# A change to a kernel

A Trainium2 kernel in raw Bass. Each change is traced through the code before it is run; then its result is given, and at the end why.

## The kernel

This version passes the check below. Parts that the changes do not touch are left out, as marked.

~~~python
from contextlib import ExitStack
import numpy as np
import concourse.bass as bass
from concourse import mybir
F32 = mybir.dt.float32
F32R = mybir.dt.float32r
U32 = mybir.dt.uint32
ACT = mybir.ActivationFunctionType
ALU = mybir.AluOpType
AX_X = mybir.AxisListType.X
P = 128
NB, NLAT, MMAX, NLON = 64, 256, 257, 512
TILES = NLAT // P
CH = NLON // P
EPS = 1e-5
GM = 8
GROUPS = (MMAX - 1) // GM
RING1 = 4
ROW = 40
OUT_LO, OUT_W = 128, 32
FAR = 1048576.0
HALF = NLON // 2
Q = NLON // 4
RE_EVEN, IM_EVEN, RE_ODD, IM_ODD = (0, Q + 1), (Q + 1, 2 * Q), (2 * Q, 3 * Q), (3 * Q, 4 * Q)
DFT_COLS = IM_ODD[1]
MID = 5
WCOLS = 2 * P
TJ = 8
MAGIC = 12582912.0
def wait(eng, sem, value):
    if isinstance(value, int) and value <= 0:
        return
    eng.wait_ge(sem, value)
class OnChip:
    def __init__(self, nc, ctx):
        def sb(name, shape, dt=F32):
            return ctx.enter_context(nc.sbuf_tensor(name, shape, dt))
        self.dft = sb("dft", [P, DFT_COLS])
        self.Khi = sb("Khi", [P, CH, NLON], F32R)
        self.Klo = sb("Klo", [P, CH, NLON], F32R)
# ... lines 41 to 45 left out
        self.bias = sb("bias", [P, 1])
        self.rows = sb("rows", [P, TILES])
        self.Whi = sb("Whi", [P, MID, WCOLS], F32R)
        self.Wlo = sb("Wlo", [P, MID, WCOLS], F32R)
        self.W5 = sb("W5", [P, MID, P + 32])
        self.W1 = sb("W1", [64, 4, P], F32R)
        self.W7 = sb("W7", [P, P + 32])
        self.fb = sb("fb", [P, 13])
        self.sel = sb("sel", [64, 2])
        self.iota = sb("iota", [P, 16])
        self.count_i = sb("count_i", [P, 1], U32)
        self.dc = sb("dc", [NB, NLAT])
def stage1_spectrum(nc, const, xs_in, pct_in, se_in, K_in, W1_in, Wm_in, others, spec, recs):
    with ExitStack() as ctx:
        def sb(name, shape, dt=F32):
            return ctx.enter_context(nc.sbuf_tensor(name, shape, dt))
        def sem(name):
            return ctx.enter_context(nc.semaphore(name))
        xg = sb("xg", [P, RING1, GM * 2, P])
        pg = sb("pg", [P, RING1, GM * 2, NLAT])
        cg = sb("cg", [P, 2, GM * 2, P])
        se = sb("se", [P, MMAX * 2])
        stage = sb("stage", [P, 2, GM, NLAT])
        rec0 = sb("rec0", [P, 8, ROW])
        Kf = sb("Kf", [P, CH, NLON])
        Wf = sb("Wf", [P, MID, WCOLS])
        W1f = sb("W1f", [64, 4, P])
        W1h = sb("W1h", [64, 4, P], F32R)
        bank = [ctx.enter_context(nc.psum_tensor(f"s1b{i}", [P, 2, NLAT], F32)) for i in range(8)]
        se_loaded = sem("se_loaded")
        loaded = [sem(f"s1_loaded{i}") for i in range(RING1)]
        scaled = sem("s1_scaled")
        summed = sem("s1_summed")
        copied = sem("s1_copied")
        stored = [sem(f"s1_stored{i}") for i in range(2)]
        const_loaded = sem("const_loaded")
        const_hi = sem("const_hi")
        const_lo = sem("const_lo")
        rec_filled = sem("rec_filled")
        rec_stored = sem("rec_stored")
        block = ctx.enter_context(nc.Block())
        @block.sync
        def _(sp):
            def load(g, b):
                sp.dma_start(xg[:, b], xs_in[:, bass.ds(g * GM * 2, GM * 2), :]).then_inc(loaded[b], 16)
                sp.dma_start(pg[:, b], pct_in[:, bass.ds(g * GM * 2, GM * 2), :]).then_inc(loaded[b], 16)
            sp.dma_start(se[:, :], se_in).then_inc(se_loaded, 16)
            for b in range(RING1):
                load(b, b)
                if b == 1:
                    for dst, src in ((Kf[:, :, :], K_in), (Wf[:, :, :], Wm_in), (W1f[:, :, :], W1_in), *others):
                        sp.dma_start(dst, src).then_inc(const_loaded, 16)
            with nc.sync.Fori(RING1, GROUPS - RING1 + 1, RING1) as g0:
                for b in range(RING1):
                    sp.wait_ge(summed, g0 + (b - RING1 + 1))
                    load(g0 + b, b)
            sp.wait_ge(summed, GROUPS - RING1 + 1)
            sp.dma_start(xg[:, 0, 0:2], xs_in[:, GROUPS * GM * 2:, :]).then_inc(loaded[0], 16)
            sp.dma_start(pg[:, 0, 0:2], pct_in[:, GROUPS * GM * 2:, :]).then_inc(loaded[0], 16)
        @block.vector
        def _(dve):
            def scale(g, b):
                wait(dve, summed, g - 1)
                nc.vector.tensor_tensor(
                    cg[:, b % 2], xg[:, b], se_view(g), ALU.mult).then_inc(scaled, 1)
            def se_view(g):
                v = se[:, bass.ds(g * GM * 2, GM * 2)]
                return v.unsqueeze(2).to_broadcast([P, GM * 2, P])
            def split_weights():
                dve.wait_ge(const_loaded, 16 * (3 + len(others)))
                dve.wait_ge(const_hi, 3)
                for lo, full, hi in ((const.Klo, Kf, const.Khi), (const.Wlo, Wf, const.Whi), (W1f, W1f, W1h)):
                    nc.vector.tensor_tensor(lo[:, :, :], full[:, :, :], hi[:, :, :].bitcast(F32),
                                            ALU.subtract).then_inc(const_lo, 1)
                dve.wait_ge(const_lo, 3)
                nc.vector.tensor_scalar(W1f[:, :, :], W1f[:, :, :], const.sel[:, 1:2], None, ALU.mult).then_inc(const_lo, 1)
                dve.wait_ge(const_lo, 4)
                nc.vector.scalar_tensor_tensor(
                    out=const.W1[:, :, :].rearrange("p a b -> p (a b)"),
                    in0=W1h[:, :, :].bitcast(F32).rearrange("p a b -> p (a b)"), scalar=const.sel[:, 0:1],
                    in1=W1f[:, :, :].rearrange("p a b -> p (a b)"), op0=ALU.mult, op1=ALU.add).then_inc(const_lo, 1)
            nc.vector.memset(rec0[:, :, 1:ROW], 0.0).then_inc(rec_filled, 1)
            nc.vector.memset(rec0[:, :, 0:1], FAR).then_inc(rec_filled, 1)
            dve.wait_ge(se_loaded, 16)
            for b in range(RING1):
                dve.wait_ge(loaded[b], 32)
                scale(b, b)
                if b == 1:
                    split_weights()
            dve.wait_ge(const_lo, 5)
            with nc.vector.Fori(RING1, GROUPS - RING1 + 1, RING1) as g0:
                for b in range(RING1):
                    dve.wait_ge(loaded[b], g0 * (32 // RING1) + 32)
                    scale(g0 + b, b)
            dve.wait_ge(loaded[0], 32 * (GROUPS // RING1 + 1))
            dve.wait_ge(summed, GROUPS - 1)
            nc.vector.tensor_tensor(
                cg[:, 0, 0:2], xg[:, 0, 0:2],
                se[:, GROUPS * GM * 2:].unsqueeze(2).to_broadcast([P, 2, P]), ALU.mult).then_inc(scaled, 1)
        @block.tensor
        def _(pe):
            def multiply(g, b):
                pe.wait_ge(scaled, g + 1)
                wait(pe, copied, (g - 1) * 4)
                for m in range(GM):
                    for h in range(2):
                        last = nc.tensor.matmul(bank[(b % 2) * 4 + m // 2][:, m % 2, :],
                                                cg[:, b % 2, m * 2 + h, :], pg[:, b, m * 2 + h, :],
                                                start=(h == 0), stop=(h == 1))
                last.then_inc(summed, 1)
            for b in range(RING1):
                multiply(b, b)
            with nc.tensor.Fori(RING1, GROUPS - RING1 + 1, RING1) as g0:
                for b in range(RING1):
                    multiply(g0 + b, b)
            pe.wait_ge(scaled, GROUPS + 1)
            pe.wait_ge(copied, (GROUPS - 1) * 4)
            for h in range(2):
                last = nc.tensor.matmul(bank[0][:, 0, :], cg[:, 0, h, :], pg[:, 0, h, :],
                                        start=(h == 0), stop=(h == 1))
            last.then_inc(summed, 1)
        @block.scalar
        def _(act):
            def copy_out(g, b):
                act.wait_ge(summed, g + 1)
                if isinstance(g, int):
                    wait(act, stored[b % 2], 32 * (g // 2))
                else:
                    act.wait_ge(stored[b % 2], g * 16 - 16 * (b % 2))
                if isinstance(g, int) and g == 0:
                    nc.scalar.copy(const.dc[:, :], bank[0][0:NB, 0, :])
                for j in range(4):
                    nc.scalar.copy(stage[:, b % 2, 2 * j:2 * j + 2, :],
                                   bank[(b % 2) * 4 + j][:, :, :]).then_inc(copied, 1)
                act.wait_ge(copied, g * 4 + 4)
                for c in range(2):
                    act.dma_start(spec[:, bass.ds(g * GM + c * NLAT, GM), :],
                                  stage[c * NB:(c + 1) * NB, b % 2]).then_inc(stored[b % 2], 16)
            for b in range(RING1):
                copy_out(b, b)
                if b == 0:
                    act.wait_ge(const_loaded, 16 * (3 + len(others)))
                    for hi, full in ((const.Khi, Kf), (const.Whi, Wf), (W1h, W1f)):
                        nc.scalar.copy(hi[:, :, :], full[:, :, :]).then_inc(const_hi, 1)
            with nc.scalar.Fori(RING1, GROUPS - RING1 + 1, RING1) as g0:
                for b in range(RING1):
                    copy_out(g0 + b, b)
            act.wait_ge(summed, GROUPS + 1)
            act.wait_ge(stored[0], 32 * (GROUPS // 2))
            nc.scalar.copy(stage[:, 0, 0, :], bank[0][:, 0, :]).then_inc(copied, 1)
            act.wait_ge(copied, GROUPS * 4 + 1)
            act.dma_start(spec[:, 0, :], stage[0:NB, 0, 0, :]).then_inc(stored[0], 16)
            act.wait_ge(stored[0], 32 * (GROUPS // 2) + 16)
            act.wait_ge(stored[1], 32 * (GROUPS // 2))
        @block.gpsimd
        def _(pool):
            pool.wait_ge(rec_filled, 2)
            view = recs.rearrange("(p q r) w -> p q r w", p=P, r=8)
            for q in range(NB * NLAT // (P * 8)):
                pool.dma_start(view[:, q], rec0[:, :, :]).then_inc(rec_stored, 16)
            pool.wait_ge(rec_stored, 16 * (NB * NLAT // (P * 8)))
def stage2_blocks(nc, const, spec, recs, out):
    with ExitStack() as ctx:
        def sb(name, shape, dt=F32):
            return ctx.enter_context(nc.sbuf_tensor(name, shape, dt))
        def sem(name):
            return ctx.enter_context(nc.semaphore(name))
        dft, Khi, Klo, band, w16 = const.dft, const.Khi, const.Klo, const.band, const.w16
        tri, ident, temp, bias, rows = const.tri, const.ident, const.temp, const.bias, const.rows
# ... lines 215 to 260 left out
        ps_dft = [ctx.enter_context(nc.psum_tensor(f"ps_dft{i}", [P, NLON], F32)) for i in range(2)]
        ps_kx = [ctx.enter_context(nc.psum_tensor(f"ps_kx{i}", [P, NLON], F32)) for i in range(2)]
        ps_av = [ctx.enter_context(nc.psum_tensor(f"ps_av{i}", [P, NLON], F32)) for i in range(2)]
        ps_l = ctx.enter_context(nc.psum_tensor("ps_l", [P, TILES, NLAT], F32))
        ps_pT = ctx.enter_context(nc.psum_tensor("ps_pT", [P, TILES, NLAT], F32))
        consts_set = sem("consts_set")
        pe_dcT = sem("pe_dcT")
# ... lines 268 to 315 left out
        block = ctx.enter_context(nc.Block())
        FIRST, LAST = -2, NB + 2
        LOOP = (7, NB - 5)
        def settled(eng):
            eng.nop(nofuse=True)
        def slots(eng, slot):
            for i in range(FIRST, LOOP[0]):
                slot(i, i % 4, lambda n: 0 <= n < NB)
            with eng.Fori(LOOP[0], LOOP[1] - 3, 4) as i0:
                for u in range(4):
                    slot(i0 + u, (LOOP[0] + u) % 4, lambda n: True)
            for i in range(LOOP[1], LAST + 1):
                slot(i, i % 4, lambda n: 0 <= n < NB)
        @block.sync
        def _(sp):
            def load(n, k):
                sp.dma_start(xt[:, k].rearrange("p (h q) w -> p h (q w)", h=2),
                             spec[n].rearrange("(h p q) w -> p h (q w)", h=2, q=2)).then_inc(x_loaded[k], 16)
            for n in range(4):
                load(n, n)
            def slot(i, k, has):
                if has(i + 6):
                    sp.wait_ge(pe_dft, (i + 2) * 2 + 2)
                    load(i + 6, (k + 2) % 4)
                if has(i - 2):
                    sp.wait_ge(act_out, (i - 2) * 2 + 2)
                    sp.dma_start(out[i - 2].rearrange("(t p) w -> p t w", p=P),
                                 o[:, k % 2]).then_inc(out_stored[k % 2], 16)
            for i in range(FIRST, LOOP[0]):
                slot(i, i % 4, lambda n: 0 <= n < NB)
            with nc.sync.Fori(LOOP[0], LOOP[1] - 7, 4) as i0:
                for u in range(4):
                    slot(i0 + u, (LOOP[0] + u) % 4, lambda n: True)
            for i in range(LOOP[1] - 4, LAST + 1):
                slot(i, i % 4, lambda n: 0 <= n < NB)
            sp.wait_ge(out_stored[0], 16 * NB // 2)
            sp.wait_ge(out_stored[1], 16 * NB // 2)
        @block.tensor
        def _(pe):
# ... lines 355 to 361 left out
            def keys(i, k):
                pe.wait_ge(dve_xTlo, i * 2 + 2)
                pe.wait_ge(act_xThi, i * 2 + 2)
                for b in range(2):
                    for e in (2 * b, 2 * b + 1):
                        last = product3(ps_kx[b][:, (e % 2) * NLAT:(e % 2 + 1) * NLAT],
                                        [(Khi[:, d, e * P:(e + 1) * P], Klo[:, d, e * P:(e + 1) * P],
                                          xThi[:, k % 2, d, :], xTlo[:, k % 2, d, :]) for d in range(CH)])
                    last.then_inc(pe_key, 1)
            def probs_T(n):
                pe.wait_ge(act_exp, n * 2 + 2)
                wait(pe, dve_pTlo, n)
                for t in range(TILES):
                    for s in range(TILES):
                        last = nc.tensor.transpose(ps_pT[:, s, t * P:(t + 1) * P],
                                                   pr[:, t, s * P:(s + 1) * P], ident[:, :])
                last.then_inc(pe_pT, 1)
            def inverse_dft(n, k):
                pe.wait_ge(x_loaded[k], n * 4 + (16 - 4 * k))
                for t in range(TILES):
                    wait(pe, dve_eo, (n - 1) * 4 + 2 * t + 2)
                    for src, cols in ((0, RE_EVEN), (2, IM_EVEN), (1, RE_ODD), (3, IM_ODD)):
                        last = nc.tensor.matmul(ps_dft[t][:, cols[0]:cols[1]], xt[:, k, src, t * P:(t + 1) * P],
                                                dft[:, cols[0]:cols[1]], start=True, stop=True)
                    last.then_inc(pe_dft, 1)
            def attend(n, k):
                pe.wait_ge(act_pThi, n + 1)
# ... lines 389 to 421 left out
            def slot(i, k, has):
                if has(i):
                    keys(i, k)
                if has(i - 3):
                    rank(i - 3, (k + 1) % 4)
                if has(i - 1):
                    probs_T(i - 1)
                if has(i + 2):
                    inverse_dft(i + 2, (k + 2) % 4)
                if has(i + 1):
                    x_T(i + 1, (k + 1) % 4)
                if has(i - 1):
                    attend(i - 1, (k + 3) % 4)
                if has(i):
                    logits(i, k)
# ... lines 437 to 443 left out
        def _(act):
            def slot(i, k, has):
                if has(i - 1):
                    act.wait_ge(pe_logit, i)
                    wait(act, pool_l, i - 1)
                    nc.scalar.activation(th[:, :, :], ps_l[:, :, :], ACT.Tanh,
                                         bias=bias[:, 0:1]).then_inc(act_tanh, 1)
                    act.wait_ge(pool_nmx, i)
                    wait(act, pe_pT, i - 1)
                    wait(act, dve_rsum, i - 3)
                    for t in range(TILES):
                        nc.scalar.activation(pr[:, t, :], lg[:, t, :], ACT.Exp, bias=nmx[:, t:t + 1],
                                             accum_out=ssum[:, (k + 1) % 2, t:t + 1]).then_inc(act_exp, 1)
                if has(i):
                    for b in range(2):
                        act.wait_ge(pe_key, i * 2 + b + 1)
                        wait(act, pe_logit, i)
                        nc.scalar.copy(keyhi[:, 2 * b:2 * b + 2, :].rearrange("p e w -> p (e w)"),
                                       ps_kx[b][:, :]).then_inc(act_keyhi, 1)
                if has(i - 3):
                    n = i - 3
                    act.wait_ge(pe_rank, n + 1)
                    wait(act, pool_idx, (n - 1) * 3)
                    nc.scalar.copy(pos[:, (k + 1) % 2, :], ps_l[:, 0, 0:3]).then_inc(act_pos, 1)
                if has(i - 1):
                    act.wait_ge(pe_pT, i)
                    wait(act, pe_av, (i - 1) * 2)
                    nc.scalar.copy(pThi[:, :, :], ps_pT[:, :, :]).then_inc(act_pThi, 1)
                if has(i + 1):
                    n = i + 1
                    act.wait_ge(dve_xn, n * 2 + 2)
                    wait(act, pe_av, (n - 3) * 2)
                    nc.scalar.copy(xnhi[:, (k + 1) % 4], xn[:, (k + 1) % 2]).then_inc(act_xnhi, 1)
                if has(i + 2):
                    n = i + 2
                    for t in range(TILES):
                        act.wait_ge(pe_dft, n * 2 + t + 1)
                        wait(act, dve_eo, (n - 1) * 4 + 2 * t + 2)
                        nc.scalar.copy(od[:, t, :], ps_dft[t][:, HALF:NLON]).then_inc(act_od, 1)
                if has(i + 1):
                    n = i + 1
                    for t in range(TILES):
                        act.wait_ge(pe_xT, n * 2 + t + 1)
                        wait(act, pe_logit, n - 1)
                        nc.scalar.copy(xThi[:, (k + 1) % 2, :, t * P:(t + 1) * P],
                                       ps_kx[t][:, :].rearrange("p (d w) -> p d w", d=CH)).then_inc(act_xThi, 1)
                if has(i - 2):
                    n = i - 2
                    act.wait_ge(pool_sc2, n * 3 + 3)
                    act.wait_ge(dve_h2, n * 2 + 2)
                    wait(act, pool_rec, (n - 1) * 4)
                    if isinstance(n, int):
                        wait(act, out_stored[k % 2], 16 * (n // 2))
                    else:
                        act.wait_ge(out_stored[k % 2], n * 8 - 8 * (k % 2))
                    for t in range(TILES):
                        nc.scalar.activation(o[:, k % 2, t], h2[:, k % 2, t], ACT.Identity,
                                             bias=sh2[:, k % 2, t:t + 1],
                                             scale=sc2[:, k % 2, t:t + 1]).then_inc(act_out, 1)
            slots(nc.scalar, slot)
# ... lines 504 to 636 left out
        def _(pool):
            def slot(i, k, has):
# ... lines 639 to 670 left out
                if has(i - 3):
# ... lines 672 to 681 left out
                    pool.wait_ge(pool_idx, n * 3 + 1)
                    nc.gpsimd.tensor_tensor(fidx[:, :], pos[:, r2, 0:2], nom[:, :], ALU.add).then_inc(pool_idx, 1)
                    pool.wait_ge(pool_idx, n * 3 + 2)
                    settled(pool)
                    nc.gpsimd.tensor_copy(idx[:, r4, :], fidx[:, :]).then_inc(pool_idx, 1)
                    nc.gpsimd.tensor_copy(rec[:, r4, :, 0], rows[:, :]).then_inc(pool_rec, 1)
                    nc.gpsimd.tensor_copy(rec[:, r4, :, 1:5],
                                          v4[:, r2, :].rearrange("p (t g) -> p t g", t=TILES)).then_inc(pool_rec, 1)
# ... lines 690 to 703 left out
                if has(i - 2):
                    n, r2 = i - 2, k % 2
                    pool.wait_ge(dve_mv2, n * 2 + 2)
                    settled(pool)
                    nc.gpsimd.tensor_scalar(ve[:, 1, :], mv2[:, r2, :, 1], EPS, None, ALU.add).then_inc(pool_ve, 1)
                    pool.wait_ge(pool_ve, n + 1 + (min(n + 4, NB) if isinstance(n, int) else n + 4))
                    nc.gpsimd.tensor_tensor(rstd2[:, r2, :], ve[:, 1, :], mhalf[:, :], ALU.pow).then_inc(pool_rstd2, 1)
                    pool.wait_ge(pool_rstd2, n + 1)
                    wait(pool, act_out, (n - 1) * 2)
                    settled(pool)
                    nc.gpsimd.tensor_scalar(sc2[:, r2, :], rstd2[:, r2, :], 1.0, None, ALU.add).then_inc(pool_sc2, 1)
                    nc.gpsimd.tensor_tensor(off[:, :], mv2[:, r2, :, 0], rstd2[:, r2, :], ALU.mult).then_inc(pool_sc2, 1)
                    pool.wait_ge(pool_sc2, n * 3 + 2)
                    nc.gpsimd.tensor_tensor(sh2[:, r2, :], dcT[:, :, bass.ds(n, 1)].rearrange("p t o -> p (t o)"), off[:, :],
                                            ALU.subtract).then_inc(pool_sc2, 1)
            pool.wait_ge(consts_set, 5)
            pool.wait_ge(dcT_set, 1)
            slots(nc.gpsimd, slot)
# ... lines 722 to 724 left out
def stage3_ffn(nc, const, recs, out):
    with ExitStack() as ctx:
        def sb(name, shape, dt=F32):
            return ctx.enter_context(nc.sbuf_tensor(name, shape, dt))
        def sem(name):
            return ctx.enter_context(nc.semaphore(name))
        Whi, Wlo, W5, W1, W7, fb, ident = const.Whi, const.Wlo, const.W5, const.W1, const.W7, const.fb, const.ident
# ... lines 732 to 744 left out
        ps_main = [ctx.enter_context(nc.psum_tensor(f"ps_main{i}", [P, 512], F32)) for i in range(5)]
        ps_x = [ctx.enter_context(nc.psum_tensor(f"ps_x{i}", [P, 512], F32)) for i in range(2)]
        ps_y = ctx.enter_context(nc.psum_tensor("ps_y", [P, 512], F32))
        start = sem("ffn_start")
        rec_loaded = [sem(f"rec_loaded{i}") for i in range(2)]
# ... lines 750 to 766 left out
        block = ctx.enter_context(nc.Block())
        LAYERS = MID + 1
        TOK = TJ * P
        STEPS = NB * NLAT // TOK
        TILES5 = 5
        DVE_HI, ACT_HI = (0, 2, 4), (1, 3)
        def steps(eng, ahead, body):
            count = eng.value_load(const.count_i[0:1, 0:1], min_val=0, max_val=NB * NLAT)
            with eng.If(count > 0):
                ahead()
            with eng.Fori(0, STEPS, 2) as s0:
                for u in range(2):
                    s = s0 + u
                    with eng.If(count > s * TOK):
                        body(s, u, lambda: eng.If(count > (s + 1) * TOK))
        @block.sync
        def _(sp):
            def load(s, u):
                sp.dma_start(rt[:, u], recs[bass.ds(s * TOK, TOK), :]
                             .rearrange("(p j) w -> p j w", p=P)).then_inc(rec_loaded[u], 16)
            def load_in_range(s, u):
                load(nc.s_assert_within(s, 0, STEPS - 1), u)
            def body(s, u, coming):
                with coming():
                    sp.wait_ge(rec_used, s + 1)
                    sp.nop(nofuse=True)
                    load_in_range(s + 1, 1 - u)
            sp.wait_ge(start, 2)
            steps(nc.sync, lambda: load(0, 0), body)
        @block.vector
        def _(dve):
# ... lines 798 to 822 left out
            def split(s, L):
                for g in range(TILES5):
                    split_tile(s, L, g)
            def results(s, u):
                r = rt[:, u]
                dve.wait_ge(pe_yT, s + 1)
                nc.vector.tensor_scalar(res[:, 0].rearrange("p (q a c) -> p q a c", q=2, a=2),
                                        ps_x[0][:, 0:2 * TJ].rearrange("p (c q a) -> p q a c", q=2, a=2),
                                        fb[:, 12:13], -1.0, ALU.add, ALU.max).then_inc(dve_res, 1)
                dve.wait_ge(dve_res, s * 4 + 1)
                nc.vector.tensor_scalar(res[:, 1], res[:, 0], 16.0, MAGIC, ALU.min, ALU.add).then_inc(dve_res, 1)
                dve.wait_ge(dve_res, s * 4 + 2)
                nc.vector.tensor_scalar(res[:, 2], res[:, 1], -MAGIC, 0.0, ALU.add, ALU.max).then_inc(dve_res, 1)
                dve.wait_ge(dve_res, s * 4 + 3)
                nc.vector.tensor_scalar(res[:, 3], res[:, 2], 15.0, None, ALU.min).then_inc(dve_res, 1)
                dve.wait_ge(dve_res, s * 4 + 4)
                nc.vector.tensor_tensor(hot[:, :, :], const.iota[:, :].unsqueeze(1).to_broadcast([P, 2 * TJ, 16]),
                                        res[:, 3].unsqueeze(2).to_broadcast([P, 2 * TJ, 16]), ALU.is_equal).then_inc(dve_hot, 1)
                dve.wait_ge(dve_hot, s + 1)
                dve.wait_ge(oc_free, s + 1)
# ... lines 843 to 847 left out
            def first():
                features(0, 0)
                split(0, 0)
# ... lines 851 to 862 left out
            dve.wait_ge(start, 2)
            steps(nc.vector, first, body)
        @block.scalar
        def _(act):
            def round_in(s):
                act.wait_ge(feat_T, s + 1)
                for a in range(2):
                    nc.scalar.copy(xin[:, a * 512:(a + 1) * 512], ps_x[a][0:64, :]).then_inc(xin_made, 1)
            def relu(s, L):
                for g in range(TILES5):
                    act.wait_ge(pe_layer, s * (TILES5 * LAYERS) + (TILES5 * L + g + 1))
                    col = (L if g < 4 else 6 + L)
                    nc.scalar.activation(act_f[:, L % 2, g], ps_main[g][:, :], ACT.Relu,
                                         bias=fb[:, col:col + 1]).then_inc(act_relu, 1)
                    if L < LAYERS - 1 and g in ACT_HI:
                        nc.scalar.activation(act_hi[:, L % 2, g], ps_main[g][:, :], ACT.Relu,
                                             bias=fb[:, col:col + 1]).then_inc(act_hi_made, 1)
            def first():
                round_in(0)
                relu(0, 0)
            def body(s, u, coming):
                for L in range(1, LAYERS - 2):
                    relu(s, L)
                with coming():
                    round_in(s + 1)
                for L in range(LAYERS - 2, LAYERS):
                    relu(s, L)
                with coming():
                    relu(s + 1, 0)
                act.wait_ge(pe_y, s + 1)
                nc.scalar.copy(y[:, :], ps_y[:, :]).then_inc(act_y, 1)
            steps(nc.scalar, first, body)
        @block.tensor
        def _(pe):
            def features_T(s):
                pe.wait_ge(feat_made, s * 5 + 5)
                pe.nop(nofuse=True)
                for j in range(TJ):
                    last = nc.tensor.transpose(ps_x[j // 4][0:64, (j % 4) * P:(j % 4 + 1) * P], feat[:, j, :], ident[:, :])
                last.then_inc(feat_T, 1)
            def first_layer(s):
                pe.wait_ge(xin_made, s * 2 + 2)
                for g in range(4):
                    wait(pe, act_relu, s * (TILES5 * LAYERS) - 4 + g)
                    nc.tensor.matmul(ps_main[g][:, :], W1[:, g // 2, :], xin[:, (g % 2) * 512:(g % 2 + 1) * 512],
                                     start=True, stop=True).then_inc(pe_layer, 1)
                wait(pe, act_relu, s * (TILES5 * LAYERS))
                for a in range(2):
                    last = nc.tensor.matmul(ps_main[4][:, :], W1[:, 2 + a, :], xin[:, a * 512:(a + 1) * 512],
                                            start=(a == 0), stop=(a == 1))
                last.then_inc(pe_layer, 1)
            def layer(s, L):
                w, src = L - 1, (L - 1) % 2
                def product(out_ap, cols, g, start, stop):
                    nc.tensor.matmul(out_ap, Whi[:, w, cols], act_hi[:, src, g], start=start, stop=False)
                    nc.tensor.matmul(out_ap, Whi[:, w, cols], act_lo[:, src, g], start=False, stop=False)
                    return nc.tensor.matmul(out_ap, Wlo[:, w, cols], act_hi[:, src, g], start=False, stop=stop)
                def split_ready(g):
                    pe.wait_ge(dve_lo, s * (TILES5 * MID) + (TILES5 * w + g + 1))
                def main(g, start):
                    split_ready(g)
                    return product(ps_main[g][:, :], slice(0, P), g, start, not start)
                def main_from_rest(g, stop):
                    at = slice(32 * g, 32 * g + 32)
                    return nc.tensor.matmul(ps_main[g][:, :], W5[at, w, 0:P], act_f[at, src, 4],
                                            start=not stop, stop=stop)
                def rest_from_main(g):
                    nc.tensor.matmul(ps_main[4][32 * g:32 * g + 32, :], W5[:, w, P:P + 32], act_f[:, src, g],
                                     start=True, stop=False)
# ... lines 932 to 944 left out
            def last_layer(s):
                src = (LAYERS - 1) % 2
                pe.wait_ge(act_relu, s * (TILES5 * LAYERS) + TILES5 * LAYERS)
                for g in range(4):
                    nc.tensor.matmul(ps_y[32 * g:32 * g + 32, :], W7[:, 0:32], act_f[:, src, g],
                                     start=True, stop=False)
                nc.tensor.matmul(ps_y[:, :], W7[:, 32:32 + P], act_f[:, src, 4],
                                 start=False, stop=True).then_inc(pe_y, 1)
            def results_T(s):
                pe.wait_ge(act_y, s + 1)
                for c in range(4):
                    last = nc.tensor.matmul(ps_x[0][:, c * 4:c * 4 + 4], y[:, c * P:(c + 1) * P], ident[:, 0:P:32],
                                            start=True, stop=True)
                last.then_inc(pe_yT, 1)
            def first():
                features_T(0)
                first_layer(0)
# ... lines 962 to 971 left out
            steps(nc.tensor, first, body)
        @block.gpsimd
        def _(pool):
            out_rows = out.rearrange("n k (g w) -> (n k g) w", w=OUT_W)
            def body(s, u, coming):
                pool.wait_ge(rec_used, s + 2)
                pool.nop(nofuse=True)
                for j in range(TJ):
                    nc.gpsimd.indirect_dma_start(
                        out=out_rows, out_offset=bass.IndirectOffsetOnAxis(ap=dest[:, j:j + 1], axis=0),
                        in_=oc[:, j, :], in_offset=None, bounds_check=NB * NLAT * (NLON // OUT_W) - 1,
                        oob_is_err=False).then_inc(scattered, 16)
                pool.wait_ge(scattered, s * (16 * TJ) + 16 * TJ)
                pool.sem_inc(oc_free, 1)
            nc.gpsimd.memset(oc[:, :, :], 0.0).then_inc(oc_free, 1)
            steps(nc.gpsimd, lambda: pool.nop(), body)
def build(nc, xs, pct, se, K, temp, bias, W1, Wm, W5, W7, fb, dft, band, w16, row, tri, ident, sel, iota, out):
    ctx = ExitStack()
    with ctx:
        spec = nc.dram_tensor("spec", (NB, 2 * NLAT, NLAT), F32, kind="Internal").ap()
        recs = nc.dram_tensor("recs", (NB * NLAT, ROW), F32, kind="Internal").ap()
        const = OnChip(nc, ctx)
        others = [(const.dft[:, :], dft), (const.band[:, :, :], band), (const.w16[:, :], w16), (const.tri[:, :], tri),
                  (const.ident[:, :], ident), (const.temp[:, :], temp.to_broadcast([P, 1])),
                  (const.bias[:, :], bias.to_broadcast([P, 1])), (const.rows[:, :], row), (const.W5[:, :, :], W5), (const.W7[:, :], W7),
                  (const.fb[:, :], fb), (const.sel[:, :], sel), (const.iota[:, :], iota)]
        stage1_spectrum(nc, const, xs, pct, se, K, W1, Wm, others, spec, recs)
        stage2_blocks(nc, const, spec, recs, out)
        stage3_ffn(nc, const, recs, out)
def constants():
    p = np.arange(P)[:, None].astype(np.float64)
    dft = np.zeros((P, DFT_COLS))
    def angle(odd, j):
        return 2 * np.pi * np.mod((2 * p + odd) * j[None, :], NLON) / NLON
    j = np.arange(Q + 1)
    jq = np.where(j[:Q] == 0, Q, j[:Q])
    dft[:, slice(*RE_EVEN)] = 2.0 * np.cos(angle(0, j))
    dft[0, slice(*RE_EVEN)] = np.cos(np.pi * j)
    dft[:, slice(*IM_EVEN)] = -2.0 * np.sin(angle(0, j[1:Q]))
    dft[:, slice(*RE_ODD)] = 2.0 * np.cos(angle(1, j[:Q]))
    dft[:, slice(*IM_ODD)] = -2.0 * np.sin(angle(1, jq))
    q = np.arange(NLAT)[:, None]
    t = np.arange(NLAT)[None, :]
    inside = (q - 6 <= t) & (t < q + 6)
    band = np.where(inside, 0.0, -10000.0).reshape(TILES, P, NLAT).transpose(1, 0, 2)
    w16 = np.tile(16.0 - np.arange(16), 4)[None, :].repeat(P, 0)
    row = (np.arange(TILES)[None, :] * P + np.arange(P)[:, None]) * 16.0 + OUT_LO // OUT_W
    tri = (np.arange(P)[:, None] < np.arange(P)[None, :])
    sel = np.zeros((64, 2))
    for at in (0, 32):
        sel[at:at + 4, 0] = 1.0
        sel[at + 4:at + 7, 1] = 1.0
    iota = np.arange(16)[None, :].repeat(P, 0)
    f = lambda a: np.ascontiguousarray(a, dtype=np.float32)
    return dict(dft=f(dft), band=f(band), w16=f(w16), row=f(row), tri=f(tri), ident=f(np.eye(P)),
                sel=f(sel), iota=f(iota))
def ffn_layout(W, b):
    T = W.transpose(0, 2, 1)
    W1 = np.zeros((64, 4, P), W.dtype)
# ... lines 1031 to 1036 left out
    Wm = np.zeros((P, MID, WCOLS), W.dtype)
    W5 = np.zeros((P, MID, P + 32), W.dtype)
# ... lines 1039 to 1045 left out
    W7 = np.zeros((P, P + 32), W.dtype)
    W7[:, 0] = T[6, 0:P, 2]
    fb = np.zeros((P, 13), b.dtype)
# ... lines 1049 to 1053 left out
    return dict(W1=W1, Wm=Wm, W5=W5, W7=W7, fb=fb)
def kernel(**inputs):
# ... lines 1056 to 1059 left out
    xs = x.reshape(NB, 2, P, MMAX, 2).transpose(2, 3, 1, 4, 0).reshape(P, MMAX * 2, P)
    pct = np.asarray(inputs["L0_tok_pct"]).reshape(MMAX, 2, P, NLAT).transpose(2, 0, 1, 3).reshape(P, MMAX * 2, NLAT)
    se = np.asarray(inputs["L0_tok_sqrt_eig"])[0].reshape(2, P, MMAX).transpose(1, 2, 0).reshape(P, MMAX * 2)
    K = np.asarray(inputs["L0_attn_K"]).reshape(CH, P, NLON).transpose(1, 0, 2)
# ... lines 1064 to 1068 left out
    for name, a in arrays.items():
        a = np.ascontiguousarray(a)
        sent[f"in_{name}_dram"] = a
        args.append(nc.dram_tensor(f"in_{name}_dram", a.shape, mybir.dt.from_np(a.dtype), kind="ExternalInput").ap())
    args.append(nc.dram_tensor("out_0_dram", (NB, NLAT, NLON), F32, kind="ExternalOutput").ap())
# ... lines 1074 to 1077 left out
~~~

## The check

Each version is built for the chip and then run in the instruction-level simulator with its race detector on. The run must end, and the outputs must be finite and agree with the reference within bounds. A version can fail by a data race, a semaphore race, a deadlock, NaN or inf, wrong values, a read of memory that it has not written, or a refusal by the build. The simulator fills memory that was never written with NaN and refuses most reads of bytes that still belong to an earlier tile.

## Change 1, to the kernel above

~~~diff
--- before.py
+++ after.py
@@ -13,9 +13,11 @@
 TILES = NLAT // P
 CH = NLON // P
 EPS = 1e-5
-GM = 8
+GM = 4
 GROUPS = (MMAX - 1) // GM
-RING1 = 4
+RING1 = 8
+SETS = 4
+PARTS = GM // 2
 ROW = 40
 OUT_LO, OUT_W = 128, 32
 FAR = 1048576.0
@@ -55,7 +57,11 @@
         self.iota = sb("iota", [P, 16])
         self.count_i = sb("count_i", [P, 1], U32)
         self.dc = sb("dc", [NB, NLAT])
-def stage1_spectrum(nc, const, xs_in, pct_in, se_in, K_in, W1_in, Wm_in, others, spec, recs):
+        self.rec0 = sb("rec0", [P, 8, ROW])
+        self.Wf = sb("Wf", [P, MID, WCOLS])
+        self.W1f = sb("W1f", [64, 4, P])
+        self.rec_filled = ctx.enter_context(nc.semaphore("rec_filled"))
+def stage1_spectrum(nc, const, xs_in, pct_in, se_in, K_in, others, spec):
     with ExitStack() as ctx:
         def sb(name, shape, dt=F32):
             return ctx.enter_context(nc.sbuf_tensor(name, shape, dt))
@@ -63,26 +69,27 @@
             return ctx.enter_context(nc.semaphore(name))
         xg = sb("xg", [P, RING1, GM * 2, P])
         pg = sb("pg", [P, RING1, GM * 2, NLAT])
-        cg = sb("cg", [P, 2, GM * 2, P])
+        cg = sb("cg", [P, SETS, GM * 2, P])
+        x_top = sb("x_top", [P, 2, P])
+        p_top = sb("p_top", [P, 2, NLAT])
+        c_top = sb("c_top", [P, 2, P])
         se = sb("se", [P, MMAX * 2])
-        stage = sb("stage", [P, 2, GM, NLAT])
-        rec0 = sb("rec0", [P, 8, ROW])
+        stage = sb("stage", [P, SETS, GM, NLAT])
         Kf = sb("Kf", [P, CH, NLON])
-        Wf = sb("Wf", [P, MID, WCOLS])
-        W1f = sb("W1f", [64, 4, P])
-        W1h = sb("W1h", [64, 4, P], F32R)
         bank = [ctx.enter_context(nc.psum_tensor(f"s1b{i}", [P, 2, NLAT], F32)) for i in range(8)]
         se_loaded = sem("se_loaded")
+        top_loaded = sem("top_loaded")
+        top_scaled = sem("top_scaled")
+        top_summed = sem("top_summed")
         loaded = [sem(f"s1_loaded{i}") for i in range(RING1)]
         scaled = sem("s1_scaled")
         summed = sem("s1_summed")
         copied = sem("s1_copied")
-        stored = [sem(f"s1_stored{i}") for i in range(2)]
+        stored = [sem(f"s1_stored{i}") for i in range(SETS)]
         const_loaded = sem("const_loaded")
         const_hi = sem("const_hi")
         const_lo = sem("const_lo")
-        rec_filled = sem("rec_filled")
-        rec_stored = sem("rec_stored")
+        top_kept = sem("top_kept")
         block = ctx.enter_context(nc.Block())
         @block.sync
         def _(sp):
@@ -90,121 +97,105 @@
                 sp.dma_start(xg[:, b], xs_in[:, bass.ds(g * GM * 2, GM * 2), :]).then_inc(loaded[b], 16)
                 sp.dma_start(pg[:, b], pct_in[:, bass.ds(g * GM * 2, GM * 2), :]).then_inc(loaded[b], 16)
             sp.dma_start(se[:, :], se_in).then_inc(se_loaded, 16)
+            sp.dma_start(x_top[:, :, :], xs_in[:, GROUPS * GM * 2:, :]).then_inc(top_loaded, 16)
+            sp.dma_start(p_top[:, :, :], pct_in[:, GROUPS * GM * 2:, :]).then_inc(top_loaded, 16)
             for b in range(RING1):
                 load(b, b)
-                if b == 1:
-                    for dst, src in ((Kf[:, :, :], K_in), (Wf[:, :, :], Wm_in), (W1f[:, :, :], W1_in), *others):
+                if b == RING1 // 2:
+                    for dst, src in ((Kf[:, :, :], K_in), *others):
                         sp.dma_start(dst, src).then_inc(const_loaded, 16)
             with nc.sync.Fori(RING1, GROUPS - RING1 + 1, RING1) as g0:
                 for b in range(RING1):
-                    sp.wait_ge(summed, g0 + (b - RING1 + 1))
+                    sp.wait_ge(summed, g0 * PARTS + (b - RING1 + 1) * PARTS)
                     load(g0 + b, b)
-            sp.wait_ge(summed, GROUPS - RING1 + 1)
-            sp.dma_start(xg[:, 0, 0:2], xs_in[:, GROUPS * GM * 2:, :]).then_inc(loaded[0], 16)
-            sp.dma_start(pg[:, 0, 0:2], pct_in[:, GROUPS * GM * 2:, :]).then_inc(loaded[0], 16)
         @block.vector
         def _(dve):
             def scale(g, b):
-                wait(dve, summed, g - 1)
+                wait(dve, summed, (g - SETS + 1) * PARTS)
                 nc.vector.tensor_tensor(
-                    cg[:, b % 2], xg[:, b], se_view(g), ALU.mult).then_inc(scaled, 1)
+                    cg[:, b % SETS], xg[:, b], se_view(g), ALU.mult).then_inc(scaled, 1)
             def se_view(g):
                 v = se[:, bass.ds(g * GM * 2, GM * 2)]
                 return v.unsqueeze(2).to_broadcast([P, GM * 2, P])
-            def split_weights():
-                dve.wait_ge(const_loaded, 16 * (3 + len(others)))
-                dve.wait_ge(const_hi, 3)
-                for lo, full, hi in ((const.Klo, Kf, const.Khi), (const.Wlo, Wf, const.Whi), (W1f, W1f, W1h)):
-                    nc.vector.tensor_tensor(lo[:, :, :], full[:, :, :], hi[:, :, :].bitcast(F32),
-                                            ALU.subtract).then_inc(const_lo, 1)
-                dve.wait_ge(const_lo, 3)
-                nc.vector.tensor_scalar(W1f[:, :, :], W1f[:, :, :], const.sel[:, 1:2], None, ALU.mult).then_inc(const_lo, 1)
-                dve.wait_ge(const_lo, 4)
-                nc.vector.scalar_tensor_tensor(
-                    out=const.W1[:, :, :].rearrange("p a b -> p (a b)"),
-                    in0=W1h[:, :, :].bitcast(F32).rearrange("p a b -> p (a b)"), scalar=const.sel[:, 0:1],
-                    in1=W1f[:, :, :].rearrange("p a b -> p (a b)"), op0=ALU.mult, op1=ALU.add).then_inc(const_lo, 1)
-            nc.vector.memset(rec0[:, :, 1:ROW], 0.0).then_inc(rec_filled, 1)
-            nc.vector.memset(rec0[:, :, 0:1], FAR).then_inc(rec_filled, 1)
             dve.wait_ge(se_loaded, 16)
+            dve.wait_ge(top_loaded, 32)
+            nc.vector.tensor_tensor(
+                c_top[:, :, :], x_top[:, :, :],
+                se[:, GROUPS * GM * 2:].unsqueeze(2).to_broadcast([P, 2, P]), ALU.mult).then_inc(top_scaled, 1)
+            nc.vector.memset(const.rec0[:, :, 1:ROW], 0.0).then_inc(const.rec_filled, 1)
+            nc.vector.memset(const.rec0[:, :, 0:1], FAR).then_inc(const.rec_filled, 1)
             for b in range(RING1):
                 dve.wait_ge(loaded[b], 32)
                 scale(b, b)
-                if b == 1:
-                    split_weights()
-            dve.wait_ge(const_lo, 5)
+                if b == RING1 - 1:
+                    dve.wait_ge(const_loaded, 16 * (1 + len(others)))
+                    dve.wait_ge(const_hi, 1)
+                    nc.vector.tensor_tensor(const.Klo[:, :, :], Kf[:, :, :], const.Khi[:, :, :].bitcast(F32),
+                                            ALU.subtract).then_inc(const_lo, 1)
+            dve.wait_ge(const_lo, 1)
             with nc.vector.Fori(RING1, GROUPS - RING1 + 1, RING1) as g0:
                 for b in range(RING1):
                     dve.wait_ge(loaded[b], g0 * (32 // RING1) + 32)
                     scale(g0 + b, b)
-            dve.wait_ge(loaded[0], 32 * (GROUPS // RING1 + 1))
-            dve.wait_ge(summed, GROUPS - 1)
-            nc.vector.tensor_tensor(
-                cg[:, 0, 0:2], xg[:, 0, 0:2],
-                se[:, GROUPS * GM * 2:].unsqueeze(2).to_broadcast([P, 2, P]), ALU.mult).then_inc(scaled, 1)
         @block.tensor
         def _(pe):
             def multiply(g, b):
                 pe.wait_ge(scaled, g + 1)
-                wait(pe, copied, (g - 1) * 4)
-                for m in range(GM):
-                    for h in range(2):
-                        last = nc.tensor.matmul(bank[(b % 2) * 4 + m // 2][:, m % 2, :],
-                                                cg[:, b % 2, m * 2 + h, :], pg[:, b, m * 2 + h, :],
-                                                start=(h == 0), stop=(h == 1))
-                last.then_inc(summed, 1)
+                wait(pe, copied, (g - SETS + 1) * PARTS)
+                for part in range(PARTS):
+                    for m in (2 * part, 2 * part + 1):
+                        for h in range(2):
+                            last = nc.tensor.matmul(bank[(b % SETS) * PARTS + part][:, m % 2, :],
+                                                    cg[:, b % SETS, m * 2 + h, :], pg[:, b, m * 2 + h, :],
+                                                    start=(h == 0), stop=(h == 1))
+                    last.then_inc(summed, 1)
+            pe.wait_ge(top_scaled, 1)
+            for h in range(2):
+                last = nc.tensor.matmul(bank[7][:, 1, :], c_top[:, h, :], p_top[:, h, :],
+                                        start=(h == 0), stop=(h == 1))
+            last.then_inc(top_summed, 1)
             for b in range(RING1):
+                if b == SETS - 1:
+                    pe.wait_ge(top_kept, 1)
                 multiply(b, b)
             with nc.tensor.Fori(RING1, GROUPS - RING1 + 1, RING1) as g0:
                 for b in range(RING1):
                     multiply(g0 + b, b)
-            pe.wait_ge(scaled, GROUPS + 1)
-            pe.wait_ge(copied, (GROUPS - 1) * 4)
-            for h in range(2):
-                last = nc.tensor.matmul(bank[0][:, 0, :], cg[:, 0, h, :], pg[:, 0, h, :],
-                                        start=(h == 0), stop=(h == 1))
-            last.then_inc(summed, 1)
         @block.scalar
         def _(act):
             def copy_out(g, b):
-                act.wait_ge(summed, g + 1)
+                act.wait_ge(summed, g * PARTS + 1)
                 if isinstance(g, int):
-                    wait(act, stored[b % 2], 32 * (g // 2))
+                    wait(act, stored[b % SETS], 32 * (g // SETS))
                 else:
-                    act.wait_ge(stored[b % 2], g * 16 - 16 * (b % 2))
-                if isinstance(g, int) and g == 0:
-                    nc.scalar.copy(const.dc[:, :], bank[0][0:NB, 0, :])
-                for j in range(4):
-                    nc.scalar.copy(stage[:, b % 2, 2 * j:2 * j + 2, :],
-                                   bank[(b % 2) * 4 + j][:, :, :]).then_inc(copied, 1)
-                act.wait_ge(copied, g * 4 + 4)
+                    act.wait_ge(stored[b % SETS], g * (32 // SETS) - (32 // SETS) * (b % SETS))
+                for j in range(PARTS):
+                    if j > 0:
+                        act.wait_ge(summed, g * PARTS + j + 1)
+                    if isinstance(g, int) and g == 0 and j == 0:
+                        nc.scalar.copy(const.dc[:, :], bank[0][0:NB, 0, :])
+                    nc.scalar.copy(stage[:, b % SETS, 2 * j:2 * j + 2, :],
+                                   bank[(b % SETS) * PARTS + j][:, :, :]).then_inc(copied, 1)
+                    if isinstance(g, int) and g == 0 and j == 0:
+                        act.wait_ge(copied, 1)
+                        act.wait_ge(top_summed, 1)
+                        nc.scalar.copy(stage[0:NB, 0, 0, :], bank[7][0:NB, 1, :]).then_inc(top_kept, 1)
+                        act.wait_ge(top_kept, 1)
+                act.wait_ge(copied, g * PARTS + PARTS)
                 for c in range(2):
                     act.dma_start(spec[:, bass.ds(g * GM + c * NLAT, GM), :],
-                                  stage[c * NB:(c + 1) * NB, b % 2]).then_inc(stored[b % 2], 16)
+                                  stage[c * NB:(c + 1) * NB, b % SETS]).then_inc(stored[b % SETS], 16)
             for b in range(RING1):
                 copy_out(b, b)
-                if b == 0:
-                    act.wait_ge(const_loaded, 16 * (3 + len(others)))
-                    for hi, full in ((const.Khi, Kf), (const.Whi, Wf), (W1h, W1f)):
-                        nc.scalar.copy(hi[:, :, :], full[:, :, :]).then_inc(const_hi, 1)
+                if b == RING1 // 2:
+                    act.wait_ge(const_loaded, 16 * (1 + len(others)))
+                    nc.scalar.copy(const.Khi[:, :, :], Kf[:, :, :]).then_inc(const_hi, 1)
             with nc.scalar.Fori(RING1, GROUPS - RING1 + 1, RING1) as g0:
                 for b in range(RING1):
                     copy_out(g0 + b, b)
-            act.wait_ge(summed, GROUPS + 1)
-            act.wait_ge(stored[0], 32 * (GROUPS // 2))
-            nc.scalar.copy(stage[:, 0, 0, :], bank[0][:, 0, :]).then_inc(copied, 1)
-            act.wait_ge(copied, GROUPS * 4 + 1)
-            act.dma_start(spec[:, 0, :], stage[0:NB, 0, 0, :]).then_inc(stored[0], 16)
-            act.wait_ge(stored[0], 32 * (GROUPS // 2) + 16)
-            act.wait_ge(stored[1], 32 * (GROUPS // 2))
-        @block.gpsimd
-        def _(pool):
-            pool.wait_ge(rec_filled, 2)
-            view = recs.rearrange("(p q r) w -> p q r w", p=P, r=8)
-            for q in range(NB * NLAT // (P * 8)):
-                pool.dma_start(view[:, q], rec0[:, :, :]).then_inc(rec_stored, 16)
-            pool.wait_ge(rec_stored, 16 * (NB * NLAT // (P * 8)))
-def stage2_blocks(nc, const, spec, recs, out):
+            for b in range(SETS):
+                act.wait_ge(stored[b], 32 * (GROUPS // SETS))
+def stage2_blocks(nc, const, ffn_consts, spec, recs, out):
     with ExitStack() as ctx:
         def sb(name, shape, dt=F32):
             return ctx.enter_context(nc.sbuf_tensor(name, shape, dt))
@@ -264,6 +255,8 @@
         ps_l = ctx.enter_context(nc.psum_tensor("ps_l", [P, TILES, NLAT], F32))
         ps_pT = ctx.enter_context(nc.psum_tensor("ps_pT", [P, TILES, NLAT], F32))
         consts_set = sem("consts_set")
+        rec_emptied = sem("rec_emptied")
+        ffn_loaded = sem("ffn_loaded")
         pe_dcT = sem("pe_dcT")
         dcT_set = sem("dcT_set")
         x_loaded = [sem(f"x_loaded{i}") for i in range(4)]
@@ -333,6 +326,12 @@
                              spec[n].rearrange("(h p q) w -> p h (q w)", h=2, q=2)).then_inc(x_loaded[k], 16)
             for n in range(4):
                 load(n, n)
+            sp.wait_ge(const.rec_filled, 2)
+            empty = recs.rearrange("(p q r) w -> p q r w", p=P, r=8)
+            for q in range(NB * NLAT // (P * 8)):
+                sp.dma_start(empty[:, q], const.rec0[:, :, :]).then_inc(rec_emptied, 16)
+            for dst, src in ffn_consts:
+                sp.dma_start(dst, src).then_inc(ffn_loaded, 16)
             def slot(i, k, has):
                 if has(i + 6):
                     sp.wait_ge(pe_dft, (i + 2) * 2 + 2)
@@ -348,6 +347,7 @@
                     slot(i0 + u, (LOOP[0] + u) % 4, lambda n: True)
             for i in range(LOOP[1] - 4, LAST + 1):
                 slot(i, i % 4, lambda n: 0 <= n < NB)
+            sp.wait_ge(ffn_loaded, 16 * len(ffn_consts))
             sp.wait_ge(out_stored[0], 16 * NB // 2)
             sp.wait_ge(out_stored[1], 16 * NB // 2)
         @block.tensor
@@ -718,6 +718,7 @@
                                             ALU.subtract).then_inc(pool_sc2, 1)
             pool.wait_ge(consts_set, 5)
             pool.wait_ge(dcT_set, 1)
+            pool.wait_ge(rec_emptied, 16 * (NB * NLAT // (P * 8)))
             slots(nc.gpsimd, slot)
             for r in range(4):
                 pool.wait_ge(rec_sent[r], 32 * (NB // 4))
@@ -745,7 +746,11 @@
         ps_main = [ctx.enter_context(nc.psum_tensor(f"ps_main{i}", [P, 512], F32)) for i in range(5)]
         ps_x = [ctx.enter_context(nc.psum_tensor(f"ps_x{i}", [P, 512], F32)) for i in range(2)]
         ps_y = ctx.enter_context(nc.psum_tensor("ps_y", [P, 512], F32))
+        W1h = sb("W1h", [64, 4, P], F32R)
+        W1r = sb("W1r", [64, 4, P])
         start = sem("ffn_start")
+        weight_hi = sem("weight_hi")
+        weight_lo = sem("weight_lo")
         rec_loaded = [sem(f"rec_loaded{i}") for i in range(2)]
         rec_used = sem("rec_used")
         oc_free = sem("oc_free")
@@ -860,6 +865,18 @@
             nc.vector.memset(feat[:, :, :], 0.0).then_inc(start, 1)
             nc.vector.memset(rt[:, :, :, :], 0.0).then_inc(rec_used, 1)
             nc.vector.memset(res[:, :, :], 0.0).then_inc(start, 1)
+            dve.wait_ge(weight_hi, 2)
+            nc.vector.tensor_tensor(W1r[:, :, :], const.W1f[:, :, :], W1h[:, :, :].bitcast(F32),
+                                    ALU.subtract).then_inc(weight_lo, 1)
+            nc.vector.tensor_tensor(Wlo[:, :, :], const.Wf[:, :, :], Whi[:, :, :].bitcast(F32),
+                                    ALU.subtract).then_inc(weight_lo, 1)
+            dve.wait_ge(weight_lo, 1)
+            nc.vector.tensor_scalar(W1r[:, :, :], W1r[:, :, :], const.sel[:, 1:2], None, ALU.mult).then_inc(weight_lo, 1)
+            dve.wait_ge(weight_lo, 3)
+            nc.vector.scalar_tensor_tensor(
+                out=W1[:, :, :].rearrange("p a b -> p (a b)"),
+                in0=W1h[:, :, :].bitcast(F32).rearrange("p a b -> p (a b)"), scalar=const.sel[:, 0:1],
+                in1=W1r[:, :, :].rearrange("p a b -> p (a b)"), op0=ALU.mult, op1=ALU.add).then_inc(weight_lo, 1)
             dve.wait_ge(start, 2)
             steps(nc.vector, first, body)
         @block.scalar
@@ -891,6 +908,8 @@
                     relu(s + 1, 0)
                 act.wait_ge(pe_y, s + 1)
                 nc.scalar.copy(y[:, :], ps_y[:, :]).then_inc(act_y, 1)
+            nc.scalar.copy(W1h[:, :, :], const.W1f[:, :, :]).then_inc(weight_hi, 1)
+            nc.scalar.copy(Whi[:, :, :], const.Wf[:, :, :]).then_inc(weight_hi, 1)
             steps(nc.scalar, first, body)
         @block.tensor
         def _(pe):
@@ -969,6 +988,7 @@
                     first_layer(s + 1)
                 last_layer(s)
                 results_T(s)
+            pe.wait_ge(weight_lo, 4)
             steps(nc.tensor, first, body)
         @block.gpsimd
         def _(pool):
@@ -993,10 +1013,11 @@
         const = OnChip(nc, ctx)
         others = [(const.dft[:, :], dft), (const.band[:, :, :], band), (const.w16[:, :], w16), (const.tri[:, :], tri),
                   (const.ident[:, :], ident), (const.temp[:, :], temp.to_broadcast([P, 1])),
-                  (const.bias[:, :], bias.to_broadcast([P, 1])), (const.rows[:, :], row), (const.W5[:, :, :], W5), (const.W7[:, :], W7),
-                  (const.fb[:, :], fb), (const.sel[:, :], sel), (const.iota[:, :], iota)]
-        stage1_spectrum(nc, const, xs, pct, se, K, W1, Wm, others, spec, recs)
-        stage2_blocks(nc, const, spec, recs, out)
+                  (const.bias[:, :], bias.to_broadcast([P, 1])), (const.rows[:, :], row)]
+        ffn_consts = [(const.Wf[:, :, :], Wm), (const.W1f[:, :, :], W1), (const.W5[:, :, :], W5), (const.W7[:, :], W7),
+                      (const.fb[:, :], fb), (const.sel[:, :], sel), (const.iota[:, :], iota)]
+        stage1_spectrum(nc, const, xs, pct, se, K, others, spec)
+        stage2_blocks(nc, const, ffn_consts, spec, recs, out)
         stage3_ffn(nc, const, recs, out)
 def constants():
     p = np.arange(P)[:, None].astype(np.float64)
~~~

### Trace

1. The diff, hunk by hunk.
- Constants: GM=4, GROUPS=64, RING1=8, SETS=4, PARTS=2.
- OnChip: adds `rec0`, `Wf`, `W1f` and the semaphore `rec_filled`.
- Stage 1 allocations: `cg` and `stage` get four slots; `x_top`, `p_top`, `c_top` are added; `W1h` goes; `stored` has four members; `top_loaded`, `top_scaled`, `top_summed`, `top_kept` are new.
- Stage 1 sync: top loads come first, constants after `b == 4`, and the ring wait is in parts.
- Stage 1 vector: top scaling comes first, the memsets target `const.rec0`, and only Klo is split, at b=7.
- Stage 1 tensor: the top product goes to `bank[7][:, 1, :]`, and there are two increments per group.
- Stage 1 scalar: copies go per part, the top row is patched into `stage` at g=0, and the final waits cover four semaphores. The gpsimd block is removed.
- Stage 2: SP clears `recs` and loads `ffn_consts`; gpsimd waits on `rec_emptied`.
- Stage 3: `W1h`, `W1r`, `weight_hi` and `weight_lo`; W1 and Wm are split here.
- build: the lists are divided.

2. Input ring. SP waits for `summed >= g0 * PARTS + (b - RING1 + 1) * PARTS`. For g=8, b=0 that is 16-14=2, so both parts of group 0 are done. For g=31, b=7 it is 48, which is group 23. For g=63 it is 112, which is group 55. The loop trips g0=8..56 cover groups 8 to 63. The vector read of the old `xg` slot precedes those matmuls through `scaled`. `loaded[b]` is waited for at `g0*4+32`: 64 at g=8 and 256 at g0=56, that is, 32 per load over eight loads. Two DMAs share each semaphore, but the wait takes their full sum and the next pair is issued only after it. No early completion can fill the count.

3. `cg` slots. Scaling g waits for `summed >= (g-3)*2`: g=4 needs 2, g=13 needs 20 (groups 0..9), g=63 needs 120 (0..59). The slot's previous user is g-4, exactly the last one covered. Group 3 gives 0 and skips its wait, on a fresh slot.

4. PSUM banks. Group g uses banks `(b % 4)*2` and the next one, so all eight are in use. PE waits for `copied >= (g-3)*2`, two increments per group, which covers g-4. Can ACT read part 0 while PE is still in that bank? The wait `summed >= g*PARTS+1` is met by the last matmul of part 0. The Trainium skill's TensorE page says matmuls start and complete in program order, and part 1 goes to the other bank. Part 1 has its own wait, `g*PARTS + j + 1`. The two m halves of a bank run one after the other with start and stop each; the second start clears bits, not data.

5. The top product. It writes bank 7, half 1, before any group. Group 3 uses banks 6 and 7, and `if b == SETS - 1: pe.wait_ge(top_kept, 1)` holds it until ACT has read. Is there a cycle? ACT needs `summed >= 1`, `copied >= 1` and `top_summed >= 1`, none of which needs group 3. `c_top` needs `top_loaded` 32 from two DMAs and `se_loaded`. No cycle.

6. The patched row. The old tail stored m=256 real to `spec[:, 0, :]` from partitions 0:64 after group 0's store. Now `stage[0:NB, 0, 0, :]` is overwritten before the store. The true m=0 row was saved in `const.dc` before the patch, and the first stage copy is waited for by `copied >= 1` before the second write. The imaginary half, partitions 64..127, stays. The store follows `top_kept >= 1` and `copied >= 2`. The dc read of bank 0 has no increment, but the next ACT copy increments after it on a queue that the PSUM page calls strict FIFO, and `pe.wait_ge` on copied for g=4 follows that. Values match the old order of writes.

7. Stage slots. Static g=4..7 waits for 32. Dynamic: g=13, b=5 waits 104-8=96, three earlier users at 32 each. g=63, b=7: 504-24=480, fifteen users. The final wait is 32*16=512 on each of four. All spec writes have landed.

8. K split. `others` now has 8 entries, plus K: 144 on `const_loaded`, and nine DMAs supply it. ACT makes Khi after copy_out(4), which needs `summed` up to 10; PE group 4 needs `scaled` 5 and `copied` 2. DVE stops for `const_hi` only after scale(7), which needs `summed` 8. No cycle. Klo is waited for before the loop.

9. Record clearing. The memsets raise `const.rec_filled` twice, the semaphore lives in the outer context, and SP waits for 2 in stage 2. `rec0` is also outer, so its bytes are not reused. Sixteen DMAs write disjoint q slices, 256 in all, and gpsimd waits for 256 before its slots. Does a record store run earlier? The store lines are left out; the printed completion waits on `rec_sent` stand in gpsimd after this gate. The gate needs nothing from gpsimd, so SP does not block.

10. FFN constants. Seven DMAs go to Wf, W1f, W5, W7, fb, sel, iota, and SP waits for 112 before leaving stage 2. Does stage 2 read any? The printed alias lines take dft, Khi, Klo, band, w16, tri, ident, temp, bias, rows, all still in the first list or split in stage 1. Other lines are left out. The first printed readers are in stage 3, after the block.

11. Stage 3 split. ACT writes W1h then Whi, `weight_hi` 2. DVE subtracts into W1r (1) and Wlo (2). `weight_lo >= 1` is met only by the first of two in-order DVE increments, so the in-place scaling of W1r follows its write, as the VectorE page requires a semaphore for a same-engine read-after-write. It increments to 3; the fused op waits for 3 and raises 4. PE waits for 4 before any step, which covers W1, Wlo and, through DVE's wait, Whi. `sel` has 64 partitions like W1h and W1r. The operand forms and dtypes are those of the moved code, all in SBUF and starting at partition 0. ACT waits on nothing from DVE before these copies, so no cycle.

12. Space. Outer tensors sum to about 47 KiB with the additions (8448 bytes). Stage 1: xg 32768, pg 65536, cg 16384, tops 4096, se 2056, stage 16384, Kf 8192, that is 145416. The total is near 189 KiB, under 208. The stage 2 and 3 totals cannot be formed since allocations are left out; they grow by 8448 bytes and by 8448+4096 bytes. PSUM stays at eight banks in stages 1 and 3. Removed names (`recs`, `W1_in`, `Wm_in`) have no remaining printed use in stage 1.

13. Weighing. No fault was found. The riskiest new access is the early top product in bank 7 with its patch into `stage`; it is closed by `pe.wait_ge(top_kept, 1)` and by `act.wait_ge(copied, 1)`. The remaining doubt is in the left-out stage 2 lines and their space. The forecast is a pass.

Verdict before the run: it passes the check (chance of passing: 84 in 100).

### Result

The version passed the check. It also gave the right result on a Trainium2 chip.

## Why change 1 passed

A near version failed with a data race:

~~~text
RaceCondition: Single-core race (core 0)
READ(stage) without proper synchronization with prior op WRITE(stage) which is Activation instruction #1, but this READ is only synchronized with Activation instructions through #0.
Prior Instruction I-611 : ACT TensorCopy wait:S[s1_summed]>=1 out=[dt.float32@stage_set:[[4096, 128], [1, 512]]] in=[dt.float32@s1b0_set:[[512, 128], [1, 512]]]  update:S[s1_copied]++1
Current Instruction I-613 : ACT TensorCopy wait:S[top_summed]>=1 out=[dt.float32@dc_set:[[256, 64], [1, 256]]] in=[dt.float32@stage_set:[[4096, 64], [1, 256]]]  update:S[dc_kept]++1
~~~

From that version to this one:

~~~diff
--- before.py
+++ after.py
@@ -90,5 +90,5 @@
         const_hi = sem("const_hi")
         const_lo = sem("const_lo")
-        dc_kept = sem("dc_kept")
+        top_kept = sem("top_kept")
         block = ctx.enter_context(nc.Block())
         @block.sync
@@ -157,5 +157,5 @@
             for b in range(RING1):
                 if b == SETS - 1:
-                    pe.wait_ge(dc_kept, 1)
+                    pe.wait_ge(top_kept, 1)
                 multiply(b, b)
             with nc.tensor.Fori(RING1, GROUPS - RING1 + 1, RING1) as g0:
@@ -173,12 +173,13 @@
                     if j > 0:
                         act.wait_ge(summed, g * PARTS + j + 1)
+                    if isinstance(g, int) and g == 0 and j == 0:
+                        nc.scalar.copy(const.dc[:, :], bank[0][0:NB, 0, :])
                     nc.scalar.copy(stage[:, b % SETS, 2 * j:2 * j + 2, :],
                                    bank[(b % SETS) * PARTS + j][:, :, :]).then_inc(copied, 1)
                     if isinstance(g, int) and g == 0 and j == 0:
+                        act.wait_ge(copied, 1)
                         act.wait_ge(top_summed, 1)
-                        nc.scalar.copy(const.dc[:, :], stage[0:NB, 0, 0, :]).then_inc(dc_kept, 1)
-                        act.wait_ge(dc_kept, 1)
-                        nc.scalar.copy(stage[0:NB, 0, 0, :], bank[7][0:NB, 1, :]).then_inc(dc_kept, 1)
-                        act.wait_ge(dc_kept, 2)
+                        nc.scalar.copy(stage[0:NB, 0, 0, :], bank[7][0:NB, 1, :]).then_inc(top_kept, 1)
+                        act.wait_ge(top_kept, 1)
                 act.wait_ge(copied, g * PARTS + PARTS)
                 for c in range(2):
~~~

The tightest place is group 0 on the scalar engine. Its first part writes `stage[:, 0, 0:2, :]`, then the top row overwrites `stage[0:NB, 0, 0, :]`, and the old row must survive in `const.dc`.

The near version made `const.dc` by reading `stage[0:NB, 0, 0, :]` straight after the copy that wrote it, waiting only on `top_summed`. The tensor engine raises that semaphore without having waited for the earlier scalar write, so it says nothing about that write. The message names this pair: I-613 reads `stage` while synchronized only through Activation instruction #0, and I-611 is #1.

This version reads `bank[0][0:NB, 0, :]`, which `act.wait_ge(summed, g * PARTS + 1)` covers, as the kernel before the change did. `act.wait_ge(copied, 1)` then orders the first stage write before the patch. Without it that write-after-write pair would likely be reported too (not run). `top_kept` orders the patch before both the store and group 3's matmuls into bank 7.

The deciding rule, that a dependence through memory between two scalar-engine instructions needs a wait or an explicit drain, is inferred from the message. The Trainium skill's VectorE page measures stale same-engine reads on that engine and for a ScalarE accumulator output used as the next op's scale, not for this copy pair. This version also gave the right result on the chip; the near version's chip behaviour is not run.

The trace in hindsight. The forecast was right. Step 6 decided it: `const.dc` is taken from PSUM before the patch, and `copied >= 1` orders the two writes of `stage`. Step 5 closed bank 7.

Recounted: ring waits 2, 48 and 112; stage waits 96, 480 and 512; `const_loaded` 144; `rec_emptied` 256; `ffn_loaded` 112; stage 1 at 145416 bytes.

Steps 9 and 10 rested on left-out stage 2 lines, and the outer sum in step 12 needs left-out shapes. The pass settles, for the simulator, that no race with the record clearing or the later constant loads is reported and that stages 2 and 3 fit.

To carry over. When a copy is moved so that it reads or overwrites what the same scalar queue has just written, check for a wait that covers that writer, or an explicit drain, between the two. A wait on another engine's semaphore does not order the pair unless that engine had waited for the writer before raising it.
